# A change to a kernel

A Trainium2 kernel in raw Bass. Each change is traced through the code before it is run; then its result is given, and at the end why.

## The inputs

The reference program's inputs, by name, type and shape:

~~~text
x: float32 [4, 512, 128]
ctx_1024: float32 [4, 32, 128]
L0_attn_ln1_w: float32 [128]
L0_attn_ln2_w: float32 [128]
L0_attn_Wq: float32 [128, 128]
L0_attn_Wk: float32 [128, 128]
L0_attn_Wv: float32 [128, 128]
L0_attn_Wg: float32 [128, 128]
L0_attn_Wo: float32 [128, 128]
L0_attn_gamma: float32 [16]
L0_attn_gn_w: float32 [128]
L0_attn_gn_b: float32 [128]
L0_attn_gate_w: float32 [352, 128]
L0_attn_up_w: float32 [352, 128]
L0_attn_down_w: float32 [128, 352]
L0_xattn_W_q: float32 [128, 128]
L0_xattn_W_k: float32 [128, 128]
L0_xattn_W_v: float32 [128, 128]
L0_xattn_W_o: float32 [128, 128]
L0_ffn_Wr: float32 [128, 8]
L0_ffn_br: float32 [8]
L0_ffn_W1: float32 [8, 128, 512]
L0_ffn_b1: float32 [8, 512]
L0_ffn_W2: float32 [8, 512, 128]
L0_ffn_b2: float32 [8, 128]
L0_ffn_gamma: float32 [128]
L0_ffn_beta: float32 [128]
L0_ffn_token_mask: int32 [4, 256]
~~~

## The kernel

This version passes the check below. Parts that the changes do not touch are left out, as marked.

~~~python
from contextlib import ExitStack
import numpy as np
import concourse.bass as bass
from concourse import mybir
F32 = mybir.dt.float32
BF16 = mybir.dt.bfloat16
I32 = mybir.dt.int32
ALU = mybir.AluOpType
ACT = mybir.ActivationFunctionType
AX = mybir.AxisListType.X
P = 128
NB, T, D = 4, 512, 128
N = NB * T
NT = N // P
TB = T // P
# ... lines 16 to 21 left out
CS = 64
TC = T // CS
NPAIR = H // 2
SC = 4
NS = N // (CS * SC)
SB = NS // NB
KC = 32
NE, TOPK = 8, 2
FF = 512
FB = FF // P
# ... lines 32 to 37 stand in the diff
ROUNDS = BITS // RB3
NC = 2 ** RB3 - 1
# ... lines 40 to 45 stand in the diff
OUT_AT = {5: 0, 7: 1}
H2_AT = {6: 0, 8: 1}
H2T_AT = {7: 0}
X2_AT = {1: 3}
X2T_AT = {1: 2, 3: 3}
XQ_AT = {2: 2, 4: 3}
OT_AT = {TB * b + 7: b for b in range(NB)}
XO_AT = {TB * b + 8: b for b in range(NB)}
X3_AT = {TB * b + 9: b for b in range(NB)}
X3T_AT = {TB * b + 12: b for b in range(NB)}
RT_AT = {TB * b + 13: b for b in range(NB)}
CROSS_STEPS = TB * (NB - 1) + 14
CONST = {}
_at = 0
for _name, _n in [("ident", 128), ("blockdiag", 128), ("headmean", 128), ("causal", CS), ("dist", CS),
                  ("after", CS), ("same_tile", 128), ("later", 128), ("left", 1), ("quad", HJ),
                  ("head", H), ("keyhead", HJ), ("iota_a", SLOT_A), ("iota_b", SLOT_B), ("token_hi", NT), ("token_lo", 1),
                  ("iota_e", NE), ("eps6", 1), ("eps5", 1), ("ones", 128)]:
# ... lines 64 to 66 left out
W1COLS = {n: (i * 128, 128) for i, n in enumerate(["q", "k", "v", "g", "o"])}
# ... lines 68 to 76 left out
for _name, _n in [("ln1", 1), ("ln2", 1), ("gnw", 1), ("gnb", 1), ("gamma_col", 1), ("gamma_row", H), ("gamma_pair", NPAIR),
                  ("br", NE), ("fg", D), ("fb", D), ("b1", NE * FB), ("b2", NE * D)]:
# ... lines 79 to 81 left out
def states(u, half):
    chunks = [SC * u + 2 * k + half for k in range(SC // 2)]
    return [c for c in chunks if c % TC < TC - 1]
# ... lines 85 to 88 left out
def plan_psum():
    jobs = []
    def job(key, sem, value):
        jobs.append((key, sem, value))
# ... lines 93 to 153 left out
            job(("oT", OT_AT[s]), "oT_ready", OT_AT[s] + 1)
        if s in XO_AT:
            job(("xo", XO_AT[s]), "r2_ready", XO_AT[s] + 1)
        if s in X3T_AT:
            job(("x3T", X3T_AT[s]), "x3T_ready", X3T_AT[s] + 1)
        if s in RT_AT:
            job(("rt", RT_AT[s]), "logits_ready", RT_AT[s] + 1)
    for r in range(ROUNDS):
# ... lines 162 to 176 stand in the diff
    with ctx:
        def sb(name, shape, dt=F32):
            return ctx.enter_context(nc.sbuf_tensor(name, shape, dt))
        sems = {}
        def sem(name):
            if name not in sems:
                sems[name] = ctx.enter_context(nc.semaphore(name))
            return sems[name]
# ... lines 185 to 187 left out
        seq = {key: n for n, (key, _, _) in enumerate(jobs)}
        def bank(key):
            return ring[seq[key] % 6]
        def room(pe, key):
            n = seq[key] - 6
            if n >= 0:
                pe.wait_ge(sem(jobs[n][1]), jobs[n][2])
        bank_full = [sem(f"bank_full{i}") for i in range(6)]
        def filled(eng, key):
            eng.wait_ge(bank_full[seq[key] % 6], seq[key] // 6 + 1)
        rows = nc.dram_tensor("rows_dram", [N, D + NE], F32, kind="Internal").ap()
        acc = nc.dram_tensor("acc_dram", [N, D], F32, kind="Internal").ap()
        X = sb("X", [P, NT, D])
        Hb = sb("Hb", [P, NT, D])
        HT = sb("HT", [P, N])
        QT = sb("QT", [P, N])
        BIG = sb("BIG", [P, HJ * N])
        QD = sb("QD", [P, N])
        KD = sb("KD", [P, NT, D])
        V = sb("V", [P, NT, D])
        VZB = sb("VZB", [P, 4 * 2 * N], BF16)[:]
        VZ = VZB.bitcast(F32).rearrange("p (s c) -> p s c", s=4)
        GT = sb("GT", [P, N])
        M = sb("M", [P, H * P])
        X1 = sb("X1", [P, NT, D])
# ... lines 213 to 226 left out
        mv = sb("mv", [P, NT, 2])
        stats = sb("stats", [P, NT, 6])
        rstd = sb("rstd", [P, NT])
# ... lines 230 to 232 left out
        QP = QT[:].bitcast(BF16).rearrange("p (w n) -> p w n", w=2)
        KE = BIG[:].bitcast(BF16).rearrange(
# ... lines 235 to 238 left out
        VS = VZB.rearrange(
# ... lines 240 to 244 left out
        X3 = GT[:].rearrange("p (t d) -> p t d", d=D)
        OT = M
# ... lines 247 to 252 left out
        EW2 = BIG[:, NE * FF:2 * NE * FF].rearrange("p (e f d) -> p e f d", e=NE, d=D)
        def const(name, a=0, n=None):
            at, width = CONST[name]
            return C[:, at + a:at + a + (width if n is None else n)]
# ... lines 257 to 262 left out
        def vec(name, a=0, n=None):
            at, width = VEC[name]
            return VC[:, at + a:at + a + (width if n is None else n)]
        def tiles(b):
            return slice(TB * b, TB * b + TB)
# ... lines 268 to 295 left out
        posB = PB[:, 3, 384:512]
        onesb = sb("onesb", [P, P], BF16)
        laterb = sb("laterb", [P, P], BF16)
        segb = sb("segb", [P, P], BF16)
        OA = VZB[:, 0:P * SLOT_A].rearrange("p (n a) -> p n a", a=SLOT_A)
        OB, OHI, OLO = [VZB[:, P * (SLOT_A + k * SLOT_B):P * (SLOT_A + (k + 1) * SLOT_B)].rearrange(
            "p (n b) -> p n b", b=SLOT_B) for k in range(3)]
# ... lines 303 to 310 stand in the diff
        AM = KD
        FIN = HT[:].rearrange("p (t d) -> p t d", d=D)
        def strips(u, half, part, head):
            base = VS[CS * head:CS * head + CS, u % 2, half, part, 0, DH * head:DH * head + DH]
            chunk = SC // 2 * 2 * NPAIR * D
            return bass.AP(base.tensor, base.offset, [list(base.ap[0]), [chunk, SC // 2], [D + 2 * DH, NPAIR],
                                                      [1, DH]])
        block = ctx.enter_context(nc.Block())
        @block.sync
        def _(sp):
            xv = x.rearrange("(t p) d -> p t d", p=P)
            few = VEC["fg"][0]
            sp.dma_start(X[:, tiles(0), :], xv[:, tiles(0), :]).then_inc(sem("in_x0"), 16)
            sp.dma_start(VC[:, 0:few], vecs[:, 0:few]).then_inc(sem("in_vec"), 16)
            sp.dma_start(C[:], consts).then_inc(sem("in_const"), 16)
            sp.dma_start(X[:, tiles(1), :], xv[:, tiles(1), :]).then_inc(sem("in_x1"), 16)
            sp.dma_start(W1[:], w1).then_inc(sem("in_w1"), 16)
            for b in range(2, NB):
                sp.dma_start(X[:, tiles(b), :], xv[:, tiles(b), :]).then_inc(sem(f"in_x{b}"), 16)
            sp.dma_start(W2[:], w2).then_inc(sem("in_w2"), 16)
            sp.dma_start(VC[:, few:], vecs[:, few:]).then_inc(sem("in_vec2"), 16)
            sp.dma_start(BT[:], bits).then_inc(sem("in_bits"), 16)
            sp.wait_ge(sem("av_done"), NB * TC)
            sp.dma_start(EW1, ew1).then_inc(sem("in_ew"), 16)
            sp.dma_start(EW2, ew2).then_inc(sem("in_ew"), 16)
            for b in range(NB):
                sp.wait_ge(sem("x3_ready"), b + 1)
                for dst in (rows[:, 0:D], acc):
                    sp.dma_start(dst.rearrange("(t p) d -> p t d", p=P)[:, tiles(b), :],
                                 X3[:, tiles(b), :]).then_inc(sem("x3_stored"), 16)
            sp.wait_ge(sem("gates_ready"), 1)
            sp.dma_start(rows[:, D:D + NE].rearrange("(t p) e -> p t e", p=P), key_te).then_inc(sem("x3_stored"), 16)
            sp.wait_ge(sem("added"), 16 * 3 * NE)
            for b in range(NB):
                sp.dma_start(AM[:, tiles(b), :], acc.rearrange("(t p) d -> p t d", p=P)[:, tiles(b), :]).then_inc(
                    sem(f"in_sum{b}"), 16)
            for b in range(NB):
                sp.wait_ge(sem("fin_ready"), b + 1)
                sp.dma_start(out.rearrange("(t p) d -> p t d", p=P)[:, tiles(b), :],
                             FIN[:, tiles(b), :]).then_inc(sem("stored"), 16)
            sp.wait_ge(sem("stored"), 16 * NB)
        @block.gpsimd
        def _(pool):
# ... lines 354 to 367 left out
            def mask_state(c):
# ... lines 369 to 374 left out
                nc.gpsimd.tensor_tensor(SM[:, c % 4, :], SR[:, n % 4, :], const("blockdiag"), ALU.mult).then_inc(
# ... lines 376 to 385 left out
            def residual(b):
                pool.wait_ge(sem("x1_ready"), b + 1)
                nc.gpsimd.tensor_tensor(X[:, tiles(b), :], X[:, tiles(b), :], X1[:, tiles(b), :],
                                        ALU.add).then_inc(sem("xx_ready"), 1)
# ... lines 390 to 393 left out
            for b in range(NB):
                nc.gpsimd.tensor_tensor(KX[:, b, :].rearrange("p (h k) -> p h k", h=H),
                                        CK[:, b * KC:(b + 1) * KC].unsqueeze(1).to_broadcast([P, H, KC]),
                                        const("head").unsqueeze(2).to_broadcast([P, H, KC]),
                                        ALU.mult).then_inc(sem("kx_ready"), 1)
                if b >= 2:
                    residual(b)
            for b in range(NB - 1):
                pool.wait_ge(sem("ln2_stats"), b + 1)
                nc.gpsimd.tensor_tensor(X3[:, tiles(b), :], R[:, tiles(b), :],
                                        mv[:, tiles(b), 0].unsqueeze(2).to_broadcast([P, TB, D]),
                                        ALU.subtract).then_inc(sem("x3_centred"), 1)
                pool.wait_ge(sem("x3_centred"), b + 1)
                pool.wait_ge(sem("ln2_rstd"), b + 1)
                nc.gpsimd.tensor_tensor(X3[:, tiles(b), :], X3[:, tiles(b), :],
                                        rstd[:, tiles(b)].unsqueeze(2).to_broadcast([P, TB, D]),
                                        ALU.mult).then_inc(sem("x3_ready"), 1)
            pool.wait_ge(sem("x3T_ready"), NB)
            nc.gpsimd.memset(XE, 0.0).then_inc(sem("xe_zero"), 1)
            pool.wait_ge(sem("xe_zero"), 1)
# ... lines 414 to 426 stand in the diff
                    if e and c == 0:
                        pool.wait_ge(sem("added"), 16 * 3 * e)
                    nc.gpsimd.indirect_dma_start(
# ... lines 430 to 448 stand in the diff
        def _(pe):
            def transposes(key, src, n=TB):
                room(pe, key)
                for t in range(n):
                    last = nc.tensor.transpose(bank(key)[:, t * P:(t + 1) * P], src(t), const("ident"))
                last.then_inc(bank_full[seq[key] % 6], 1)
            def done(key, last):
                last.then_inc(bank_full[seq[key] % 6], 1)
            def token_layout(key, b, w):
                room(pe, key)
                for t in range(TB):
                    s = TB * b + t
                    last = nc.tensor.matmul(bank(key)[:, t * D:(t + 1) * D], HT[:, s * P:(s + 1) * P], w,
                                            start=True, stop=True)
                done(key, last)
            pe.wait_ge(sem("in_const"), 16)
            def h_to_T(b):
                pe.wait_ge(sem("h_ready"), b + 1)
                transposes(("hT", b), lambda t: Hb[:, TB * b + t, :])
# ... lines 468 to 470 left out
            for b in range(NB):
                pe.wait_ge(sem("hT_ready"), b + 1)
                for n in "qk":
                    room(pe, (n, b))
                    done((n, b), nc.tensor.matmul(bank((n, b))[:], wa(n), HT[:, toks(b)], start=True, stop=True))
# ... lines 476 to 480 left out
            room(pe, ("ck",))
            done(("ck",), nc.tensor.matmul(bank(("ck",))[:, 0:NB * KC], wb("xk"), wb("ctx"), start=True, stop=True))
            for b in range(NB):
                key = ("cv", b)
                room(pe, key)
                done(key, nc.tensor.matmul(bank(key)[:, 0:D], wb("ctxrep", b * P, P), wb("xv"), start=True, stop=True))
            PARTS = ((0, 0), (0, 1), (1, 0))
            def scores(u):
                pe.wait_ge(sem("kexp_ready"), u // SB + 1)
                pe.wait_ge(sem("qd_ready"), u // SB + 1)
                for g in range(HG):
                    key = ("s", u, g)
                    room(pe, key)
                    rows32 = slice(32 * g, 32 * g + 32)
                    for i in range(SC):
                        at = slice(CS * (SC * u + i), CS * (SC * u + i + 1))
                        for r in range(2):
                            for wk, wq in PARTS:
                                last = nc.tensor.matmul(bank(key)[:, (2 * i + r) * CS:(2 * i + r + 1) * CS],
# ... lines 500 to 502 left out
                    done(key, last)
            def chunk_states(u):
                pe.wait_ge(sem("kd_ready"), u // SB + 1)
                pe.wait_ge(sem("v_ready"), u // SB + 1)
                for half in range(2):
                    key = ("kv", u, half)
                    room(pe, key)
                    here = slice(CS * half, CS * half + CS)
                    for k, c in enumerate(states(u, half)):
                        last = nc.tensor.matmul(bank(key)[:, k * D:(k + 1) * D], KD[here, c // 2, :],
                                                V[here, c // 2, :], start=True, stop=True)
                    done(key, last)
            def retained(c):
# ... lines 516 to 523 left out
                for r in range(NPAIR):
# ... lines 525 to 527 left out
                    for wv, wp in PARTS:
                        at = (2 * i + r % 2) * CS
                        last = nc.tensor.matmul(y, VS[:, u % 2, i, wv, r, :],
# ... lines 531 to 533 left out
                last.then_inc(sem("av_done"), 1)
# ... lines 535 to 540 left out
            def retention_out(b):
# ... lines 542 to 544 left out
                for t in range(TB):
                    last = nc.tensor.matmul(bank(key)[:, t * D:(t + 1) * D],
# ... lines 547 to 577 left out
            def down(b):
# ... lines 579 to 581 left out
                for t in range(TB):
                    for m in range(3):
                        last = nc.tensor.matmul(bank(key)[:, t * D:(t + 1) * D],
# ... lines 585 to 616 left out
            for s in range(CROSS_STEPS):
                if s < NT:
                    key = ("xs", s)
                    pe.wait_ge(sem("xq_ready"), s // TB + 1)
# ... lines 621 to 630 left out
                if 4 <= s < NT + 4:
                    key = ("pv", s - 4)
                    room(pe, key)
                    pe.wait_ge(sem("pT_ready"), s - 3)
                    for g in range(HG):
                        last = nc.tensor.matmul(bank(key)[:, g * PV:(g + 1) * PV],
                                                PT[:, (s - 4) % 4, g * P:(g + 1) * P],
                                                VX[:, (s - 4) // TB, g, :], start=True, stop=True)
                    done(key, last)
                if s in OT_AT:
                    b = OT_AT[s]
                    pe.wait_ge(sem("att_ready"), TB * (b + 1))
                    transposes(("oT", b), lambda t: ATT[:, TB * b + t, :])
                if s in XO_AT:
                    b = XO_AT[s]
                    key = ("xo", b)
                    room(pe, key)
                    pe.wait_ge(sem("oT_ready"), b + 1)
                    for t in range(TB * b, TB * b + TB):
                        last = nc.tensor.matmul(bank(key)[:, (t % TB) * D:(t % TB + 1) * D], OT[:, t * P:(t + 1) * P],
                                                wb("xo"), start=True, stop=True)
                    done(key, last)
                if s in X3T_AT:
                    b = X3T_AT[s]
                    pe.wait_ge(sem("x3_ready"), b + 1)
                    transposes(("x3T", b), lambda t: X3[:, TB * b + t, :])
                if s in RT_AT:
                    b = RT_AT[s]
                    key = ("rt", b)
                    room(pe, key)
                    pe.wait_ge(sem("x3T_ready"), b + 1)
                    for t in range(TB):
                        last = nc.tensor.matmul(bank(key)[:, t * NE:(t + 1) * NE],
                                                HT[:, (TB * b + t) * P:(TB * b + t + 1) * P], wb("router"),
                                                start=True, stop=True)
                    done(key, last)
            for r in range(ROUNDS):
                key = ("cnt", r)
                room(pe, key)
                for t in range(NT):
                    if t in (0, NT_FIRST):
                        pe.wait_ge(sem("above_ready"), 2 * r + (t > 0) + 1)
                    last = nc.tensor.matmul(bank(key)[:, 0:NC * NE], onesb[:], above[:, :, :, t].rearrange(
                        "p c e -> p (c e)"), start=(t == 0), stop=(t == NT - 1))
                done(key, last)
            def ranks(key, marks, extra):
                if extra is not None:
                    nc.tensor.matmul(bank(key)[:, 0:P], onesb[:], extra, start=True, stop=False)
                nc.tensor.matmul(bank(key)[:, 0:P], onesb[:], running.rearrange("p e t -> p (e t)"),
                                 start=(extra is None), stop=False)
                done(key, nc.tensor.matmul(bank(key)[:, 0:P], laterb[:], marks.rearrange("p e t -> p (e t)"),
                                           start=False, stop=True))
            room(pe, ("eq",))
            pe.wait_ge(sem("eq_ready"), 1)
            ranks(("eq",), eq_th, gt_sum.unsqueeze(2).to_broadcast([P, NE, NT]))
# ... lines 686 to 692 stand in the diff
                for e in (2 * g, 2 * g + 1):
                    o = bank(key)[0:SLOT_A, (e % 2) * SLOT_B:(e % 2 + 1) * SLOT_B]
                    for t in range(NT):
                        n = e * NT + t
# ... lines 697 to 727 stand in the diff
            def link(ins):
                chain[0] += 1
                ins.then_inc(sem("act_step"), 1)
                act.wait_ge(sem("act_step"), chain[0])
            def inv_sqrt(dst, tmp, src, name, scale, eps):
                link(nc.scalar.activation(tmp, src, ACT.Ln, bias=const(eps), scale=scale))
                nc.scalar.activation(dst, tmp, ACT.Exp, scale=-0.5).then_inc(sem(name), 1)
# ... lines 735 to 737 left out
            def rms_rstd(b):
                act.wait_ge(sem("rms_sum"), b + 1)
                inv_sqrt(rstd[:, tiles(b)], lnv[:, tiles(b)], mv[:, tiles(b), 0], "rms_rstd", 1.0 / D, "eps6")
            rms_rstd(0)
            rms_rstd(1)
            nc.scalar.activation(e_row, vec("gamma_row"), ACT.Exp, scale=-1.0).then_inc(sem("e_ready"), 1)
            nc.scalar.activation(e_pair, vec("gamma_pair"), ACT.Exp, scale=-1.0).then_inc(sem("e_ready"), 1)
            nc.scalar.activation(e_col, vec("gamma_col"), ACT.Exp, scale=-1.0).then_inc(sem("e_ready"), 1)
# ... lines 746 to 751 left out
            nc.scalar.activation(DQ[:], const("after"), ACT.Exp, scale=small[:, 144:145]).then_inc(sem("dq_ready"), 1)
            link(nc.scalar.mul(small[:, 145:146], const("left"), -1.0))
            nc.scalar.activation(DK[:].rearrange("p (h d) -> p h d", h=H),
                                 lg_row.unsqueeze(2).to_broadcast([P, H, DH]), ACT.Exp,
# ... lines 756 to 758 left out
            def h_T(b):
                filled(act, ("hT", b))
                nc.scalar.activation(HT[:, toks(b)], bank(("hT", b))[:], ACT.Copy,
                                     scale=vec("ln1")).then_inc(sem("hT_ready"), 1)
# ... lines 763 to 766 left out
            for b in range(NB):
# ... lines 768 to 776 left out
                nc.scalar.copy(VP[:, 0, tiles(b), :], by_tile(bank(("v", b))[:])).then_inc(sem("vhi_ready"), 1)
                nc.scalar.copy(V[:, tiles(b), :], by_tile(bank(("v", b))[:])).then_inc(sem("v_ready"), 1)
# ... lines 779 to 787 left out
            def rms2_rstd(b):
                act.wait_ge(sem("rms2_sum"), b + 1)
                inv_sqrt(rstd[:, tiles(b)], lnv[:, tiles(b)], mv[:, tiles(b), 0], "rms2_rstd", 1.0 / D, "eps6")
            def h2_T(b):
                filled(act, ("h2T", b))
                nc.scalar.activation(HT[:, toks(b)], bank(("h2T", b))[:], ACT.Copy,
                                     scale=vec("ln2")).then_inc(sem("h2T_ready"), 1)
# ... lines 795 to 802 left out
            def ln_rstd(b, which):
                act.wait_ge(sem(f"{which}_stats"), b + 1)
                inv_sqrt(rstd[:, tiles(b)], lnv[:, tiles(b)], mv[:, tiles(b), 1], f"{which}_rstd", 1.0, "eps5")
# ... lines 806 to 808 left out
            def cross_q(b):
                filled(act, ("xq", b))
                nc.scalar.copy(QT[:, toks(b)], bank(("xq", b))[:]).then_inc(sem("xq_ready"), 1)
# ... lines 812 to 845 left out
            ln_rstd(0, "ln1")
# ... lines 847 to 849 left out
            ln_rstd(1, "ln1")
            cross_q(0)
            x2_T(1)
            ln_rstd(2, "ln1")
            cross_q(1)
            for s in range(CROSS_STEPS):
# ... lines 856 to 859 left out
                if s in X2_AT:
                    ln_rstd(X2_AT[s], "ln1")
# ... lines 862 to 874 left out
                if s in X3_AT:
                    ln_rstd(X3_AT[s], "ln2")
# ... lines 877 to 881 left out
            nc.scalar.activation(top[:, 2, :], top[:, 2, :], ACT.Exp).then_inc(sem("top_exp"), 1)
            act.wait_ge(sem("in_vec2"), 16)
            for e in range(NE):
                for f in range(FB):
                    filled(act, ("h1", e, f))
                    if e >= 2:
                        filled(act, ("y", e - 2, 2))
# ... lines 889 to 896 stand in the diff
                last.then_inc(sem(name), 1)
# ... lines 898 to 909 stand in the diff
            def link(ins):
                chain[0] += 1
                ins.then_inc(sem("dve_step"), 1)
                dve.wait_ge(sem("dve_step"), chain[0])
            tt, ts, stt = nc.vector.tensor_tensor, nc.vector.tensor_scalar, nc.vector.scalar_tensor_tensor
            def sum_squares(b, src, squares, name):
                link(tt(squares[:, tiles(b), :], src[:, tiles(b), :], src[:, tiles(b), :], ALU.mult))
                nc.vector.tensor_reduce(mv[:, tiles(b), 0], squares[:, tiles(b), :], AX, ALU.add).then_inc(
# ... lines 918 to 921 left out
            def rms_apply(b):
                dve.wait_ge(sem("rms_rstd"), b + 1)
                tt(Hb[:, tiles(b), :], X[:, tiles(b), :], rstd[:, tiles(b)].unsqueeze(2).to_broadcast([P, TB, D]),
                   ALU.mult).then_inc(sem("h_ready"), 1)
# ... lines 926 to 930 left out
            link(ts(e_pair, e_pair, 1e19, None, ALU.min))
            ts(e_pair, e_pair, 1.0, None, ALU.add).then_inc(sem("e1_ready"), 1)
            link(ts(e_row, e_row, 1e19, None, ALU.min))
            ts(e_row, e_row, 1.0, None, ALU.add).then_inc(sem("e1_ready"), 1)
            link(ts(e_col, e_col, 1e19, None, ALU.min))
            ts(e_col, e_col, 1.0, None, ALU.add).then_inc(sem("e1_ready"), 1)
            dve.wait_ge(sem("g64_ready"), 1)
            mask = M[:, 0:512].rearrange("p (r t) -> p r t", r=NPAIR)
            tt(mask, const("dist").unsqueeze(1).to_broadcast([P, NPAIR, CS]),
               lg_pair.unsqueeze(2).to_broadcast([P, NPAIR, CS]), ALU.mult).then_inc(sem("logmask_ready"), 1)
# ... lines 941 to 945 left out
            tt(mask, mask, const("causal").unsqueeze(1).to_broadcast([P, NPAIR, CS]), ALU.mult).then_inc(
                sem("mask_ready"), 1)
            for b in range(NB):
                filled(dve, ("q", b))
                dve.wait_ge(sem("q_ready"), b + 1)
                tt(QP[:, 1, toks(b)], bank(("q", b))[:], QP[:, 0, toks(b)], ALU.subtract).then_inc(sem("qlo_ready"), 1)
                dve.wait_ge(sem("dq_ready"), 1)
                tt(QD[:, toks(b)].rearrange("p (c t) -> p c t", t=CS),
                   bank(("q", b))[:].rearrange("p (c t) -> p c t", t=CS),
                   DQ[:].unsqueeze(1).to_broadcast([P, TC, CS]), ALU.mult).then_inc(sem("qd_ready"), 1)
# ... lines 956 to 958 left out
                tt(KP[:, b % 2, 1, :], bank(("k", b))[:], KP[:, b % 2, 0, :], ALU.subtract).then_inc(
# ... lines 960 to 962 left out
                tt(KD[:, tiles(b), :], by_tile(bank(("kt", b))[:]), DK[:].unsqueeze(1).to_broadcast([P, TB, D]),
                   ALU.mult).then_inc(sem("kd_ready"), 1)
                dve.wait_ge(sem("klo_ready"), b + 1)
                for w in range(2):
                    for j in range(HJ):
                        last = ts(KE[:, w, TC * b:TC * b + TC, j, :],
                                  KP[:, b % 2, w, :].rearrange("p (c s) -> p c s", s=CS), const("quad", j, 1), None, ALU.mult)
                last.then_inc(sem("kexp_ready"), 1)
                filled(dve, ("v", b))
                dve.wait_ge(sem("v_ready"), b + 1)
                tt(VP[:, 1, tiles(b), :], by_tile(bank(("v", b))[:]), VP[:, 0, tiles(b), :], ALU.subtract).then_inc(
# ... lines 974 to 976 left out
            for b in range(NB):
                filled(dve, ("cv", b))
                tt(VX[:, b, :, 0:32].rearrange("p g (j e) -> p g j e", j=HJ),
                   bank(("cv", b))[:, 0:D].rearrange("p (g j e) -> p g j e", g=HG, j=HJ),
                   const("keyhead").unsqueeze(1).unsqueeze(3).to_broadcast([P, HG, HJ, DH]), ALU.mult).then_inc(
                       sem("cv_ready"), 1)
            nc.vector.tensor_copy(VX[:, :, :, 32:PV].rearrange("p b g j -> p (b g) j"),
                                  const("keyhead").unsqueeze(1).to_broadcast([P, NB * HG, HJ])).then_inc(
                                      sem("vx_ready"), 1)
            dve.wait_ge(sem("mask_ready"), 1)
            def score_rest(n):
                dve.wait_ge(sem("phi_ready"), n + 1)
                tt(PP[:, 1, n % 8, :], P32[:, n % 3, :], PP[:, 0, n % 8, :], ALU.subtract).then_inc(
                    sem("plo_ready"), 1)
            def group_stats(b):
# ... lines 992 to 994 left out
                stt(gs[:, b, 1:2], gs[:, b, 0:1], gs[:, b, 0:1], gs[:, b, 1:2], ALU.mult, ALU.add).then_inc(
                    sem("gn_part"), 1)
            def group_var(b):
                filled(dve, ("gn", b))
                link(nc.vector.tensor_copy(gs[:, b, 2:4], bank(("gn", b))[:, 0:2]))
                stt(gs[:, b, 3:4], gs[:, b, 2:3], gs[:, b, 2:3], gs[:, b, 3:4], ALU.mult,
                    ALU.subtract).then_inc(sem("gn_var"), 1)
            def group_affine(b):
# ... lines 1003 to 1005 left out
                ts(gs[:, b, 7:8], gs[:, b, 7:8], -1.0, None, ALU.mult).then_inc(sem("gn_affine"), 1)
            def gate_y(b):
# ... lines 1008 to 1011 left out
                tt(YG[:, b % 2, :], YN[:, b % 2, :], GT[:, toks(b)], ALU.mult).then_inc(sem("yg_ready"), 1)
            def x1_out(b):
                filled(dve, ("o", b))
                tt(X1[:, tiles(b), :], by_tile(bank(("o", b))[:]), X[:, tiles(b), :], ALU.add).then_inc(
# ... lines 1016 to 1020 left out
            def rms2_apply(b):
                dve.wait_ge(sem("rms2_rstd"), b + 1)
                tt(H2[:, tiles(b), :], X1[:, tiles(b), :], rstd[:, tiles(b)].unsqueeze(2).to_broadcast([P, TB, D]),
                   ALU.mult).then_inc(sem("h2_ready"), 1)
            for u in range(NS + 1):
# ... lines 1026 to 1031 left out
                if u < NS:
                    for g in range(HG):
# ... lines 1034 to 1037 left out
                        tt(P32[:, n % 3, :].rearrange("p (i c) -> p i c", i=SC),
                           bank(("s", u, g))[:].rearrange("p (i c) -> p i c", i=SC),
                           M[:, g * P:(g + 1) * P].unsqueeze(1).to_broadcast([P, SC, P]), ALU.mult).then_inc(
# ... lines 1041 to 1043 left out
                    for c in range(SC * u, SC * u + SC):
# ... lines 1045 to 1055 left out
                        else:
                            dve.wait_ge(sem("raw_ready"), n)
                            stt(SR[:, n % 4, :], SR[:, (n - 1) % 4, :], g64, kv, ALU.mult, ALU.add).then_inc(
# ... lines 1059 to 1069 left out
            def layer_stats(b, src, which):
                for t in range(TB * b, TB * b + TB):
                    last = nc.vector.bn_stats(stats[:, t, :], src[:, t, :])
                link(last)
                for t in range(TB * b, TB * b + TB):
                    last = nc.vector.bn_aggr(mv[:, t, :], stats[:, t, :])
                last.then_inc(sem(f"{which}_stats"), 1)
            def layer_apply(b, dst, src, which):
                dve.wait_ge(sem(f"{which}_rstd"), b + 1)
                dve.wait_ge(sem(f"{which}_stats"), b + 1)
                for t in range(TB * b, TB * b + TB):
                    last = ts(dst[:, t, :], src[:, t, :], mv[:, t, 0:1], rstd[:, t:t + 1], ALU.subtract, ALU.mult)
                return last
            def mlp_out(b):
                filled(dve, ("dn", b))
                dve.wait_ge(sem("xx_ready"), b + 1)
                tt(R[:, tiles(b), :], by_tile(bank(("dn", b))[:]), X[:, tiles(b), :], ALU.add).then_inc(
# ... lines 1087 to 1089 left out
            def mlp_act(b):
                for m in range(3):
# ... lines 1092 to 1096 left out
                    tt(A[0:MB[m], 3 * (b % 2) + m, :], bank(("up", b, m))[0:MB[m], :], SG[0:MB[m], n % 2, :],
                       ALU.mult).then_inc(sem("a_ready"), 1)
# ... lines 1099 to 1121 left out
            nc.vector.tensor_copy(onesb[:], const("ones")).then_inc(sem("table_ready"), 1)
            nc.vector.tensor_copy(laterb[:], const("later")).then_inc(sem("table_ready"), 1)
            nc.vector.tensor_copy(segb[:], const("same_tile")).then_inc(sem("table_ready"), 1)
            for s in range(CROSS_STEPS):
# ... lines 1126 to 1135 left out
                if s < NT:
# ... lines 1137 to 1139 left out
                    tt(SD[:, s % 4, :].rearrange("p (h k) -> p h k", h=H), sc,
                       xmax[:, s % 2, :].unsqueeze(2).to_broadcast([P, H, KC]), ALU.subtract).then_inc(
                           sem("sd_ready"), 1)
                if 4 <= s < NT + 4:
                    dve.wait_ge(sem("den_ready"), n + 1)
                    tt(ATT[:, n, :].rearrange("p (g j e) -> p g j e", g=HG, j=HJ),
                       pv[:, :, 0:32].rearrange("p g (j e) -> p g j e", j=HJ),
                       den.unsqueeze(3).to_broadcast([P, HG, HJ, DH]), ALU.mult).then_inc(sem("att_ready"), 1)
                if s in X2_AT:
                    x2_out(X2_AT[s])
                if s in XO_AT:
                    b = XO_AT[s]
                    filled(dve, ("xo", b))
                    tt(R[:, tiles(b), :], by_tile(bank(("xo", b))[:]), X2[:, tiles(b), :], ALU.add).then_inc(
# ... lines 1154 to 1156 left out
                if X3_AT.get(s) == NB - 1:
                    dve.wait_ge(sem("x3_ready"), NB - 1)
                    layer_apply(NB - 1, X3, R, "ln2").then_inc(sem("x3_ready"), 1)
                if s in RT_AT:
                    b = RT_AT[s]
                    filled(dve, ("rt", b))
                    tt(logits[:, tiles(b), :], bank(("rt", b))[:, 0:TB * NE].rearrange("p (t e) -> p t e", e=NE),
                       vec("br").unsqueeze(1).to_broadcast([P, TB, NE]), ALU.add).then_inc(sem("logits_ready"), 1)
# ... lines 1165 to 1177 left out
            tt(top[:, 2, :], top[:, 1, :], top[:, 0, :], ALU.subtract).then_inc(sem("top_ready"), 1)
# ... lines 1179 to 1185 left out
            link(tt(pick2, pick2, wide(top[:, 5, :]), ALU.mult))
            link(tt(pick1, pick1, pick2, ALU.add))
            tt(key_et.rearrange("p e t -> p t e"), pick1, rtmp, ALU.add).then_inc(sem("gate_ready"), 1)
            tt(key_te, pick1, rtmp, ALU.add).then_inc(sem("gates_ready"), 1)
# ... lines 1190 to 1193 left out
            for r in range(ROUNDS):
                dve.wait_ge(sem("thr_ready"), r + 1)
                tt(thr.bitcast(I32), cand[:, r % 2, 0:1, :].bitcast(I32).to_broadcast([P, NC, NE]),
                   BT[:, NC * r:NC * (r + 1)].unsqueeze(2).to_broadcast([P, NC, NE]), ALU.bitwise_or).then_inc(
                       sem("tries_ready"), 1)
                dve.wait_ge(sem("tries_ready"), r + 1)
                for t in (slice(0, NT_FIRST), slice(NT_FIRST, NT)):
                    shape = [P, NC, NE, t.stop - t.start]
                    tt(above[:, :, :, t], key_et[:, :, t].unsqueeze(1).to_broadcast(shape),
                       thr.unsqueeze(3).to_broadcast(shape), ALU.is_ge).then_inc(sem("above_ready"), 1)
                filled(dve, ("cnt", r))
                link(stt(cand[:, r % 2, 1:NC + 1, :], bank(("cnt", r))[:, 0:NC * NE].rearrange("p (c e) -> p c e", e=NE),
                         float(CAP), thr, ALU.is_ge, ALU.mult))
# ... lines 1207 to 1209 left out
            found = cand[:, ROUNDS % 2, 0, :].unsqueeze(2).to_broadcast([P, NE, NT])
            link(tt(eq_th, key_et, found, ALU.is_equal))
            link(tt(gt_th, key_et, found, ALU.is_gt))
            link(nc.vector.tensor_tensor_scan(running.rearrange("p e t -> p (e t)"), segb[:],
                                              eq_th.rearrange("p e t -> p (e t)"), 0.0, ALU.mult, ALU.add))
            with nc.allow_low_precision("counts up to the number of tiles"):
                nc.vector.tensor_reduce(gt_sum, gt_th, AX, ALU.add).then_inc(sem("eq_ready"), 1)
            filled(dve, ("eq",))
            link(stt(eq_th, bank(("eq",))[:, 0:P].rearrange("p (e t) -> p e t", e=NE), float(CAP), eq_th,
                     ALU.is_le, ALU.mult))
            tt(sel, gt_th, eq_th, ALU.add).then_inc(sem("sel_ready"), 1)
            dve.wait_ge(sem("sel_ready"), 1)
            nc.vector.tensor_tensor_scan(running.rearrange("p e t -> p (e t)"), segb[:],
                                         sel.rearrange("p e t -> p (e t)"), 0.0, ALU.mult, ALU.add).then_inc(
                                             sem("run_ready"), 1)
            filled(dve, ("sel",))
            stt(slot.rearrange("p (e t) -> p e t", e=NE), bank(("sel",))[:, 0:P].rearrange("p (e t) -> p e t", e=NE),
                -1.0 - FAR, sel, ALU.add, ALU.mult).then_inc(sem("pos_ready"), 1)
            dve.wait_ge(sem("pos_ready"), 1)
            link(ts(slotI, slot, float(FAR), None, ALU.add))
            link(ts(posA.bitcast(I32), slotI, SLOT_A - 1, None, ALU.bitwise_and))
            link(ts(posB.bitcast(I32), slotI, 5, None, ALU.logical_shift_right))
            def one_hots(g):
                n = slice(2 * NT * g, 2 * NT * (g + 1))
                link(tt(OB[:, n, :], const("iota_b").unsqueeze(1).to_broadcast([P, 2 * NT, SLOT_B]),
                        posB.bitcast(I32)[:, n].unsqueeze(2).to_broadcast([P, 2 * NT, SLOT_B]), ALU.is_equal))
                tt(OA[:, n, :], const("iota_a").unsqueeze(1).to_broadcast([P, 2 * NT, SLOT_A]),
                   posA.bitcast(I32)[:, n].unsqueeze(2).to_broadcast([P, 2 * NT, SLOT_A]),
                   ALU.is_equal).then_inc(sem("onehot_a"), 1)
                for e in (2 * g, 2 * g + 1):
                    m = slice(NT * e, NT * (e + 1))
                    tt(OHI[:, m, :], OB[:, m, :], const("token_hi").unsqueeze(2).to_broadcast([P, NT, SLOT_B]),
                       ALU.mult).then_inc(sem("onehot_hi"), 1)
                ts(OLO[:, n, :], OB[:, n, :], const("token_lo"), None, ALU.mult).then_inc(sem("onehot_ready"), 1)
            def slot_tokens(g):
                filled(dve, ("idx", g))
                lists = bank(("idx", g))[0:SLOT_A, 0:2 * SLOT_B].rearrange("p (e b) -> p e b", e=2)
                for q in range(4):
# ... lines 1248 to 1289 stand in the diff
    def put(name, value):
        at, n = CONST[name]
        c[:, at:at + n] = value
    put("ident", i == j)
    put("blockdiag", i // DH == j // DH)
    put("headmean", (i // DH == j // DH) / DH)
    jc = np.arange(CS)[None, :]
# ... lines 1297 to 1312 left out
    put("ones", 1)
# ... lines 1314 to 1318 left out
def kernel(**inputs):
# ... lines 1320 to 1336 left out
    vecs = np.concatenate([attn("ln1_w")[:, None], attn("ln2_w")[:, None], attn("gn_w")[:, None],
# ... lines 1338 to 1340 left out
                           a["L0_ffn_b1"].reshape(NE * FB, P).T, row(a["L0_ffn_b2"])], 1)
    ew1 = a["L0_ffn_W1"].transpose(1, 0, 2)
    ew2 = a["L0_ffn_W2"].reshape(NE, FB, P, D).transpose(2, 0, 1, 3)
    arrays = {"x_dram": a["x"].reshape(N, D), "const_dram": c, "bits_dram": bits, "w1_dram": w1, "w2_dram": w2,
# ... lines 1345 to 1349 left out
    args.append(nc.dram_tensor("out_dram", [N, D], F32, kind="ExternalOutput").ap())
# ... lines 1351 to 1353 left out
~~~

## The check

Each version is built for the chip and then run in the instruction-level simulator with its race detector on. The run must end, and the outputs must be finite and agree with the reference within bounds. A version can fail by a data race, a semaphore race, a deadlock, NaN or inf, wrong values, a read of memory that it has not written, or a refusal by the build. The simulator fills memory that was never written with NaN and refuses most reads of bytes that still belong to an earlier tile.

## Change 1, to the kernel above

~~~diff
--- before.py
+++ after.py
@@ -32,6 +32,7 @@
 CAP = (N * 5 // 4 + NE - 1) // NE
 CH = [128, 128, CAP - 256]
 SLOT_A, SLOT_B = 32, CAP // 32
+XS = 4
 FAR = 4096
 BITS = 30
 RB3 = 3
@@ -40,6 +41,7 @@
 NT_FIRST = 9
 PV = 32 + HJ
 SCALE = float(DH) ** -0.5
+ACT_BATCHES = (0, 2)
 GATES_AT = 1
 GN_AT = {3: 0, 5: 1, 7: 2}
 YG_AT = {4: 0, 6: 1, 8: 2}
@@ -162,15 +164,29 @@
         job(("cnt", r), "thr_ready", r + 2)
     job(("eq",), "sel_ready", 1)
     job(("sel",), "pos_ready", 1)
-    for g in range(NE // 2):
+    def slots(g):
         job(("idx", g), "idx_ready", 4 * (g + 1))
-    for e in range(NE):
-        for c in range(3):
+    def transposed(e, chunks=range(3)):
+        for c in chunks:
             job(("xeT", e, c), "xeT_ready", 3 * e + c + 1)
+    def hidden(e):
         for f in range(FB):
             job(("h1", e, f), "h1_ready", FB * e + f + 1)
-        for c in range(3):
-            job(("y", e, c), "ye_ready", 3 * e + c + 1)
+    slots(0)
+    slots(1)
+    slots(2)
+    transposed(0)
+    slots(3)
+    hidden(0)
+    transposed(1)
+    for e in range(NE):
+        if e + 1 < NE:
+            hidden(e + 1)
+        job(("y", e, 0), "ye_ready", 3 * e + 1)
+        if e + 2 < NE:
+            transposed(e + 2)
+        job(("y", e, 1), "ye_ready", 3 * e + 2)
+        job(("y", e, 2), "ye_ready", 3 * e + 3)
     return jobs
 def decoder_layer(nc, x, consts, bits, w1, w2, vecs, ew1, ew2, out):
     ctx = ExitStack()
@@ -303,8 +319,8 @@
         key_te = PB[:, 4, 0:128].rearrange("p (t e) -> p t e", e=NE)
         X3F = V
         idx = sb("idx", [P, NE, 3], I32)
-        XE = QT[:, 0:9 * (D + NE)].rearrange("p (s c d) -> p s c d", s=3, d=D + NE)
-        XET = QT[:, 9 * (D + NE):9 * (D + NE) + 2 * CAP].rearrange("p (s c) -> p s c", s=2)
+        XE = QT[:, 0:XS * 3 * (D + NE)].rearrange("p (s c d) -> p s c d", s=XS, d=D + NE)
+        XET = X1[:].rearrange("p t d -> p (t d)")[:, 0:2 * CAP].rearrange("p (s c) -> p s c", s=2)
         H1A = [M[:, 0:FB * CAP].rearrange("p (f c) -> p f c", f=FB),
                QD[:, 0:FB * CAP].rearrange("p (f c) -> p f c", f=FB)]
         YE = PB[:, 5:7, :].rearrange("p s c -> p (s c)")[:, 0:6 * D].rearrange("p (s d) -> p s d", d=D)
@@ -414,13 +430,13 @@
             pool.wait_ge(sem("x3_stored"), 16 * (2 * NB + 1))
             def gather(e):
                 pool.wait_ge(sem("idx_ready"), 4 * (e // 2 + 1))
-                if e >= 3:
-                    pool.wait_ge(sem("ye_ready"), 3 * (e - 2))
+                if e >= XS:
+                    pool.wait_ge(sem("ye_ready"), 3 * (e - XS + 1))
                 for c in range(3):
                     nc.gpsimd.indirect_dma_start(
-                        out=XE[0:CH[c], e % 3, c, :], out_offset=None, in_=rows,
+                        out=XE[0:CH[c], e % XS, c, :], out_offset=None, in_=rows,
                         in_offset=bass.IndirectOffsetOnAxis(ap=idx[0:CH[c], e, c:c + 1], axis=0),
-                        bounds_check=N - 1, oob_is_err=False).then_inc(sem(f"gathered{e % 3}"), 16)
+                        bounds_check=N - 1, oob_is_err=False).then_inc(sem(f"gathered{e % XS}"), 16)
             def scatter(e):
                 for c in range(3):
                     pool.wait_ge(sem("ye_ready"), 3 * e + c + 1)
@@ -430,19 +446,19 @@
                         out=acc, out_offset=bass.IndirectOffsetOnAxis(ap=idx[0:CH[c], e, c:c + 1], axis=0),
                         in_=YE[0:CH[c], 3 * (e % 2) + c, :], in_offset=None,
                         bounds_check=N - 1, oob_is_err=False, compute_op=ALU.add).then_inc(sem("added"), 16)
-            gather(0)
-            gather(1)
-            for b in range(NB):
-                nc.gpsimd.tensor_tensor(X3F[:, tiles(b), :], X3[:, tiles(b), :],
-                                        vec("fb").unsqueeze(1).to_broadcast([P, TB, D]), ALU.add).then_inc(
-                                            sem("x3f_ready"), 1)
+            for e in range(XS - 1):
+                gather(e)
             for e in range(NE):
-                if e + 2 < NE:
-                    gather(e + 2)
+                if e + XS - 1 < NE:
+                    gather(e + XS - 1)
                 scatter(e)
             pool.wait_ge(sem("x3f_ready"), NB)
-            for b in range(NB):
-                pool.wait_ge(sem("scaled_ready"), b + 1)
+            for n, b in enumerate(ACT_BATCHES):
+                pool.wait_ge(sem("ln3_applied"), n + 1)
+                nc.gpsimd.tensor_tensor(AM[:, tiles(b), :], AM[:, tiles(b), :],
+                                        vec("fg").unsqueeze(1).to_broadcast([P, TB, D]), ALU.mult).then_inc(
+                                            sem("scaled_ready"), 1)
+                pool.wait_ge(sem("scaled_ready"), n + 1)
                 nc.gpsimd.tensor_tensor(AM[:, tiles(b), :], AM[:, tiles(b), :], X3F[:, tiles(b), :],
                                         ALU.add).then_inc(sem("sum_ready"), 1)
         @block.tensor
@@ -686,7 +702,7 @@
             room(pe, ("sel",))
             pe.wait_ge(sem("run_ready"), 1)
             ranks(("sel",), sel, None)
-            for g in range(NE // 2):
+            def slot_lists(g):
                 key = ("idx", g)
                 room(pe, key)
                 pe.wait_ge(sem("onehot_ready"), g + 1)
@@ -697,31 +713,47 @@
                         nc.tensor.matmul(o, OA[:, n, :], OHI[:, n, :], start=(t == 0), stop=False)
                         last = nc.tensor.matmul(o, OA[:, n, :], OLO[:, n, :], start=False, stop=(t == NT - 1))
                 done(key, last)
-            pe.wait_ge(sem("in_ew"), 32)
-            pe.wait_ge(sem("in_vec2"), 16)
-            for e in range(NE):
+            def expert_rows_to_T(e):
                 for c in range(3):
                     key = ("xeT", e, c)
                     room(pe, key)
-                    pe.wait_ge(sem(f"gathered{e % 3}"), 16 * 3 * (e // 3 + 1))
-                    done(key, nc.tensor.transpose(bank(key)[:, 0:CH[c]], XE[0:CH[c], e % 3, c, 0:D],
+                    pe.wait_ge(sem(f"gathered{e % XS}"), 16 * 3 * (e // XS + 1))
+                    done(key, nc.tensor.transpose(bank(key)[:, 0:CH[c]], XE[0:CH[c], e % XS, c, 0:D],
                                                   const("ident")[0:CH[c], 0:CH[c]]))
+            def expert_hidden(e):
                 pe.wait_ge(sem("xeT_ready"), 3 * e + 3)
                 for f in range(FB):
                     key = ("h1", e, f)
                     room(pe, key)
                     done(key, nc.tensor.matmul(bank(key)[:, 0:CAP], EW1[:, e, f * P:(f + 1) * P], XET[:, e % 2, :],
                                                start=True, stop=True))
+            def expert_out(e, c):
+                key = ("y", e, c)
+                room(pe, key)
                 pe.wait_ge(sem("h1_ready"), FB * (e + 1))
-                for c in range(3):
-                    key = ("y", e, c)
-                    room(pe, key)
-                    o = bank(key)[0:CH[c], 0:D]
-                    for f in range(FB):
-                        nc.tensor.matmul(o, H1A[e % 2][:, f, c * P:c * P + CH[c]], EW2[:, e, f, :],
-                                         start=(f == 0), stop=False)
-                    done(key, nc.tensor.matmul(o, const("ones", 0, CH[c])[0:1, :], vec("b2", e * D, D)[0:1, :],
-                                               start=False, stop=True))
+                o = bank(key)[0:CH[c], 0:D]
+                for f in range(FB):
+                    nc.tensor.matmul(o, H1A[e % 2][:, f, c * P:c * P + CH[c]], EW2[:, e, f, :],
+                                     start=(f == 0), stop=False)
+                done(key, nc.tensor.matmul(o, const("ones", 0, CH[c])[0:1, :], vec("b2", e * D, D)[0:1, :],
+                                           start=False, stop=True))
+            slot_lists(0)
+            slot_lists(1)
+            slot_lists(2)
+            expert_rows_to_T(0)
+            slot_lists(3)
+            pe.wait_ge(sem("in_ew"), 32)
+            pe.wait_ge(sem("in_vec2"), 16)
+            expert_hidden(0)
+            expert_rows_to_T(1)
+            for e in range(NE):
+                if e + 1 < NE:
+                    expert_hidden(e + 1)
+                expert_out(e, 0)
+                if e + 2 < NE:
+                    expert_rows_to_T(e + 2)
+                expert_out(e, 1)
+                expert_out(e, 2)
         @block.scalar
         def _(act):
             chain = [0]
@@ -889,8 +921,8 @@
                     nc.scalar.activation(H1A[e % 2][:, f, :], bank(("h1", e, f))[:, 0:CAP], ACT.Gelu,
                                          bias=vec("b1", e * FB + f, 1)).then_inc(sem("h1_ready"), 1)
             act.preload_act_table_set("natural_log_exp_and_others")
-            def apply(b, dst, which, name):
-                act.wait_ge(sem(f"{which}_shift"), b + 1)
+            def apply(b, dst, which, n, name):
+                act.wait_ge(sem(f"{which}_shift"), n + 1)
                 for t in range(TB * b, TB * b + TB):
                     last = nc.scalar.activation(dst[:, t, :], AM[:, t, :], ACT.Identity, bias=lnv[:, t:t + 1],
                                                 scale=rstd[:, t:t + 1])
@@ -898,12 +930,11 @@
             for b in range(NB + 2):
                 if b < NB:
                     ln_rstd(b, "ln3")
+                if b in ACT_BATCHES:
+                    apply(b, AM, "ln3", ACT_BATCHES.index(b), "ln3_applied")
                 if 2 <= b:
                     ln_rstd(b - 2, "ln4")
-                if b < NB:
-                    apply(b, AM, "ln3", "ln3_applied")
-                if 2 <= b:
-                    apply(b - 2, FIN, "ln4", "fin_ready")
+                    apply(b - 2, FIN, "ln4", b - 2, "fin_ready")
         @block.vector
         def _(dve):
             chain = [0]
@@ -1248,42 +1279,63 @@
                     n = 3 if q < SLOT_B - 8 else 2
                     ts(idx[32 * q:32 * q + 32, 2 * g:2 * g + 2, 0:n], lists[:, :, q:SLOT_B:4], float(FAR), None,
                        ALU.add).then_inc(sem("idx_ready"), 1)
-            for g in range(NE // 2 + 1):
-                if g < NE // 2:
-                    one_hots(g)
-                if g:
-                    slot_tokens(g - 1)
-            for e in range(NE + 1):
-                if e < NE:
-                    for c in range(3):
-                        filled(dve, ("xeT", e, c))
-                        nc.vector.tensor_copy(XET[:, e % 2, c * P:c * P + CH[c]],
-                                              bank(("xeT", e, c))[:, 0:CH[c]]).then_inc(sem("xeT_ready"), 1)
-                for c in range(3) if e < NE else []:
-                    filled(dve, ("y", e, c))
-                    if e >= 2 and c == 0:
-                        dve.wait_ge(sem("added"), 16 * 3 * (e - 1))
-                    ts(YE[0:CH[c], 3 * (e % 2) + c, :], bank(("y", e, c))[0:CH[c], 0:D],
-                       XE[0:CH[c], e % 3, c, D + e:D + e + 1], None, ALU.mult).then_inc(sem("ye_ready"), 1)
+            def expert_rows(e):
+                for c in range(3):
+                    filled(dve, ("xeT", e, c))
+                    nc.vector.tensor_copy(XET[:, e % 2, c * P:c * P + CH[c]],
+                                          bank(("xeT", e, c))[:, 0:CH[c]]).then_inc(sem("xeT_ready"), 1)
+            def gated(e, c):
+                filled(dve, ("y", e, c))
+                if e >= 2 and c == 0:
+                    dve.wait_ge(sem("added"), 16 * 3 * (e - 1))
+                ts(YE[0:CH[c], 3 * (e % 2) + c, :], bank(("y", e, c))[0:CH[c], 0:D],
+                   XE[0:CH[c], e % XS, c, D + e:D + e + 1], None, ALU.mult).then_inc(sem("ye_ready"), 1)
+            one_hots(0)
+            one_hots(1)
+            slot_tokens(0)
+            one_hots(2)
+            slot_tokens(1)
+            one_hots(3)
+            slot_tokens(2)
+            expert_rows(0)
+            slot_tokens(3)
+            expert_rows(1)
+            for e in range(NE):
+                gated(e, 0)
+                if e + 2 < NE:
+                    expert_rows(e + 2)
+                gated(e, 1)
+                gated(e, 2)
+                if e < NB:
+                    tt(X3F[:, tiles(e), :], X3[:, tiles(e), :], vec("fb").unsqueeze(1).to_broadcast([P, TB, D]),
+                       ALU.add).then_inc(sem("x3f_ready"), 1)
             def shift(b, which):
                 dve.wait_ge(sem(f"{which}_rstd"), b + 1)
                 stt(lnv[:, tiles(b)], mv[:, tiles(b), 0], -1.0, rstd[:, tiles(b)], ALU.mult, ALU.mult).then_inc(
                     sem(f"{which}_shift"), 1)
-            for b in range(NB + 2):
+            for b in range(NB + 1):
                 if b < NB:
                     dve.wait_ge(sem(f"in_sum{b}"), 16)
                     layer_stats(b, AM, "ln3")
-                if 2 <= b:
-                    dve.wait_ge(sem("sum_ready"), b - 1)
-                    layer_stats(b - 2, AM, "ln4")
-                if b < NB:
+                if b in ACT_BATCHES:
                     shift(b, "ln3")
-                if 2 <= b:
-                    shift(b - 2, "ln4")
-                if 1 <= b <= NB:
-                    dve.wait_ge(sem("ln3_applied"), b)
-                    tt(AM[:, tiles(b - 1), :], AM[:, tiles(b - 1), :],
-                       vec("fg").unsqueeze(1).to_broadcast([P, TB, D]), ALU.mult).then_inc(sem("scaled_ready"), 1)
+                elif b < NB:
+                    dve.wait_ge(sem("ln3_stats"), b + 1)
+                    for t in range(TB * b, TB * b + TB):
+                        last = stt(AM[:, t, :], AM[:, t, :], mv[:, t, 0:1], vec("fg"), ALU.subtract, ALU.mult)
+                    link(last)
+                if b - 1 in ACT_BATCHES:
+                    dve.wait_ge(sem("sum_ready"), ACT_BATCHES.index(b - 1) + 1)
+                if b:
+                    layer_stats(b - 1, AM, "ln4")
+                if b < NB and b not in ACT_BATCHES:
+                    dve.wait_ge(sem("ln3_rstd"), b + 1)
+                    dve.wait_ge(sem("x3f_ready"), NB)
+                    for t in range(TB * b, TB * b + TB):
+                        last = stt(AM[:, t, :], AM[:, t, :], rstd[:, t:t + 1], X3F[:, t, :], ALU.mult, ALU.add)
+                    link(last)
+                if b:
+                    shift(b - 1, "ln4")
 def constants():
     c = np.zeros((P, NCONST), np.float32)
     i, j = np.arange(P)[:, None], np.arange(P)[None, :]
~~~

### Trace

1. Hunks in order.
 - Constants: `XS = 4`, `ACT_BATCHES = (0, 2)`.
 - `plan_psum`: new order of the idx, xeT, h1 and y jobs over the 6-bank ring.
 - Views: XE in QT grows from 3 to 4 slots; XET moves from QT to X1.
 - Pool: gather modulus and waits become XS; the X3F add is removed; the tail multiplies by fg and adds X3F for batches 0 and 2 only.
 - PE: the expert loop becomes `slot_lists`, `expert_rows_to_T`, `expert_hidden`, `expert_out`, interleaved.
 - ACT tail: `apply` takes a count `n`; ln3 apply runs only for batches 0 and 2.
 - DVE: expert work is reordered and X3F is computed here; the tail loop is `range(NB + 1)`, with batches 1 and 3 normalised by `stt`.

2. Space and shapes. CAP = (2560+7)//8 = 320, CH = [128, 128, 64], D+NE = 136. XE takes 4·3·136 = 1632 of QT's 2048 columns, less than the old 1224+640 = 1864. XET takes 640 of X1's 2048. Both fit. X1's last printed reader outside DVE is Pool's `residual`, which increments `xx_ready`; DVE waits for that in `mlp_out`, long before `expert_rows(0)`. Other views of X1 may stand in the lines left out; nothing printed conflicts.

3. Does a gather overwrite an XE slot in use? gather(4) writes slot 0 after `pool.wait_ge(sem("ye_ready"), 3 * (e - XS + 1))`, which is 3, so all three `gated(0, c)` are finished, and the transposes before them. gather(7) waits for 12, expert 3. PE waits `16 * 3 * (e // XS + 1)`: 48 for e=0..3 and 96 for e=4..7, each time the full count of every gather issued on that semaphore. The Trainium skill (DMA page) says that only the full count means the data has landed. This closes.

4. PSUM order. Job numbers relative to idx0: idx0–2 = 0–2, xeT0 = 3–5, idx3 = 6, h1(0) = 7–10, xeT1 = 11–13, h1(1) = 14–17, y00 = 18, xeT2 = 19–21, y01 = 22, y02 = 23, h1(2) = 24–27, y10 = 28. PE issues in the same order.
 - 8 needs idx2 consumed, by `slot_tokens(2)`, which waits on nothing from h1.
 - 12 needs idx3, consumed by `slot_tokens(3)`, which stands before `expert_rows(1)` on DVE.
 - 24 needs y00, from `gated(0, 0)`; 25–27 need xeT2, from `expert_rows(2)`, next on DVE.
 - 28 needs y01, consumed just after.
 - The pattern then repeats every ten jobs. No cycle over banks.

5. XET reuse: `expert_rows(e + 2)` writes slot e%2 after `gated(e, 0)`, whose `filled` follows y(e,0). PE issued the h1(e) matmuls earlier, and the TensorE page of the Trainium skill states that matmuls start and complete in program order. Closed. H1A: ACT waits for `("y", e - 2, 2)` before it writes h1(e), and PE issues that job before h1(e). Closed.

6. `added` in the expert phase: `gated(2, 0)` waits 48, from scatter(0). Pool's order is gather(3), scatter(0), gather(4), scatter(1), gather(5); each gather's `ye_ready` count was already met by the previous scatter. No cycle.

7. X3F on DVE reads `vec("fb")`, loaded under `in_vec2`. Is it ordered? PE waits `in_vec2` before `expert_hidden(0)`, and DVE gets y(0,0) from PE afterwards through `filled`. Closed. Four increments bring `x3f_ready` to NB = 4, which both Pool and DVE wait for.

8. Tail, DVE at b=0: waits `in_sum0`; `layer_stats(0, AM, "ln3")` makes `ln3_stats` 1; `shift(0, "ln3")` waits `ln3_rstd` 1 and makes `ln3_shift` 1. ACT at b=0: `ln_rstd(0, "ln3")` waits `ln3_stats` 1 and makes `ln3_rstd` 1; `apply(0, AM, "ln3", 0, "ln3_applied")` waits `ln3_shift` 1 and makes `ln3_applied` 1. Pool multiplies and adds: `scaled_ready` 1, `sum_ready` 1. Batch 0 works.

9. DVE at b=1: `layer_stats(1, AM, "ln3")` makes `ln3_stats` 2. The `elif` waits for 2 and applies `stt` with mean and fg: SBUF operands and a [P, 1] scalar, the form that `stt` already takes. Then `ACT_BATCHES.index(0) + 1` = 1, `sum_ready` is met, and `layer_stats(0, AM, "ln4")` makes `ln4_stats` 1. Next comes `ln3_rstd` ≥ 2, which ACT supplies at its b=1 by `ln_rstd(1, "ln3")`. The second `stt` and its link finish. The last line of the trip is `shift(b - 1, "ln4")` = `shift(0, "ln4")`, which begins `dve.wait_ge(sem(f"{which}_rstd"), b + 1)`: `ln4_rstd` ≥ 1.

10. Who gives `ln4_rstd` 1? Only `ln_rstd(0, "ln4")` on ACT, under `if 2 <= b:`, so at ACT's b=2. What precedes it there? `if b < NB: ln_rstd(b, "ln3")` with b=2, which begins `act.wait_ge(sem(f"{which}_stats"), b + 1)`: `ln3_stats` ≥ 3. Then `apply(2, AM, "ln3", 1, ...)` waits `ln3_shift` ≥ 2.

11. Who gives `ln3_stats` 3? `layer_stats` increments once per call, on its last `bn_aggr`. The third ln3 call is `layer_stats(2, AM, "ln3")` at DVE's b=2, after the `shift(0, "ln4")` that ends b=1. `ln3_shift` 2 comes from `shift(2, "ln3")`, also in b=2. So DVE holds at `ln4_rstd` 1 while ACT holds at `ln3_stats` 3 with the count at 2.

12. Can anything break the cycle? ACT at b=1 does only `ln_rstd(1, "ln3")`: 1 is not in `ACT_BATCHES` and `2 <= 1` is false. Each engine's waits stand in its own program order, so neither can pass its wait. No printed line outside these loops increments `ln3_stats` or `ln4_rstd`, and both tail loops are printed whole. The removed DVE loop ran ln4 for `b - 2` under `if 2 <= b`, in step with ACT; the new DVE loop runs it for `b - 1`, one trip earlier, while ACT kept two.

13. Remaining tail places: Pool's second pass waits `ln3_applied` 2, which never comes; SP waits `fin_ready` 1, which never comes. The lnv and rstd reuse of batch 0 is ordered by `ln3_applied`, then `sum_ready`, then `ln4_stats`. No race is seen before the stop.

14. Weighing: the expert phase closes on its banks, slots and counts. The tail has a cycle on every schedule: DVE in `shift(0, "ln4")` against ACT in `ln_rstd(2, "ln3")`. No output store is issued, as `fin_ready` stays at 0. The forecast is a deadlock.

Verdict before the run: it deadlocks (chance of passing: 3 in 100).

### Result

The version deadlocked.

~~~text
DeadlockException: Deadlock detected!
simulate(): machine quiescent with 31 timeline(s) still parked — deadlock:
  core 0 I-4277: parked on SemWait { wait: SyncWait { sync_type: semaphore, id: 214, ant_name: Some("ln3_stats"), wait_mode: sem_ge_imm, wait_value: Some(3), wait_reg: None }, receive_overhead_ns: 8 }
  core 0 I-5522: parked on SemWait { wait: SyncWait { sync_type: semaphore, id: 218, ant_name: Some("ln4_rstd"), wait_mode: sem_ge_imm, wait_value: Some(1), wait_reg: None }, receive_overhead_ns: 7 }
[cut]
~~~

## Trying a fix

Steps 9 to 12 found this. In the message I-4277 waits for `ln3_stats` 3, ACT's wait in `ln_rstd(2, "ln3")`; I-5522 waits for `ln4_rstd` 1, DVE's in `shift(0, "ln4")`. The rest is cut. ACT must run ln4 one trip behind ln3, as DVE does.

~~~diff
--- before.py
+++ after.py
@@ -928,12 +928,12 @@
                                                 scale=rstd[:, t:t + 1])
                 last.then_inc(sem(name), 1)
-            for b in range(NB + 2):
+            for b in range(NB + 1):
                 if b < NB:
                     ln_rstd(b, "ln3")
                 if b in ACT_BATCHES:
                     apply(b, AM, "ln3", ACT_BATCHES.index(b), "ln3_applied")
-                if 2 <= b:
-                    ln_rstd(b - 2, "ln4")
-                    apply(b - 2, FIN, "ln4", b - 2, "fin_ready")
+                if b:
+                    ln_rstd(b - 1, "ln4")
+                    apply(b - 1, FIN, "ln4", b - 1, "fin_ready")
         @block.vector
         def _(dve):
~~~

At b=1 ACT now supplies `ln4_rstd` 1 from `ln4_stats` 1, which DVE gives before `shift(0, "ln4")`. The later trips pair likewise up to b=4, and `fin_ready` reaches 4. Reuse of `lnv`, `rstd` and `mv` stays ordered through `ln3_applied`, `sum_ready`, `ln3_rstd` and `ln4_stats`. The risk is a race or wrong value that the deadlock hid, such as another view of `X1` in left-out lines; it looks small. Chance of passing: 88 in 100.

The patched version passed the check.

The patched version passed; it was not run on a chip. The patch cures the fault: ScalarE's tail follows VectorE's trips, with no added wait and no part of the change undone. It gives up ScalarE's one-trip slack before ln4, which VectorE had already dropped. "ACT must run ln4 one trip behind ln3" is too strong: VectorE could have gone back to two.

## Why change 1 failed

The deciding rule comes from the code: each engine takes its waits in program order, and neither semaphore has another producer in the printed tail. Before the change both engines ran ln4 for `b - 2` under `if 2 <= b:`, and that agreement protected these lines. A chip would hang as well; the Trainium skill's page on debugging hangs lists an unsatisfiable set of semaphore waits as a cause (not run).

The trace in hindsight. Steps 10 and 11 decided it, and both hold. Recounted: `y00` is job 18, `h1(2)` is 24–27, `y10` is 28; XE takes 1632 columns. Step 4 overstates one detail: the ten-job pattern holds only through e = 5, and the shorter last two trips (jobs 74–83) close as well.

Step 2 rested partly on left-out lines for other views of X1. The patched version keeps the XET move, the bank order, the gather slots and the X3F move, so the result supports their closure in the simulator; it settles nothing about the chip.

To carry over. When the order of the stages, or the number of trips between them, changes on one engine of a software-pipelined loop, walk the partner engines' loops with real trip numbers: the producer of a wait must not stand behind a wait that can be met only by what the waiting engine does later.
